# Graph attention layer, then a basis-decomposed relational graph convolution, with normalisation

A Trainium2 kernel in raw Bass, and a series of changes to it. Each change is traced through the code, then its result is given.

Edges come in 101 groups of 8 tiles, and each group's tiles fall into windows of table columns whose start is read from `first`. In the attention layer GpSimd gathers source rows into `g0`, ScalarE takes the exponential, VectorE forms `msg`, and PE sums messages and weights into PSUM, which `add0` adds to `aggT` and `denT` in `big`. A chunk loop then normalises, and the relational layer repeats the scheme with `select1`, `sel1` and `agg1`. A flag sends data that do not fit this scheme down a slower path, edge by edge. Every order between engines, and between dependent VectorE instructions, comes from counted semaphores such as `s_msg`, `s_agg`, `s_a0` and `s_sel`.

## The inputs

The reference program's inputs, by name, type and shape:

~~~text
x: float32 [3125, 128]
src: int32 [103125]
dst: int32 [103125]
edge_type_32: int32 [103125]
edge_weight1: float32 [103125, 1]
L0_gnn_W: float32 [128, 128]
L0_gnn_att_src: float32 [8, 16]
L0_gnn_att_dst: float32 [8, 16]
L0_gnn_bias: float32 [128]
L1_gnn_weight: float32 [8, 128, 128]
L1_gnn_w_comp: float32 [32, 8]
L1_gnn_loop_weight: float32 [128, 128]
L1_gnn_h_bias: float32 [128]
~~~

## The kernel

This version passes the check below. Parts that the changes do not touch are left out, as marked.

~~~python
from contextlib import ExitStack
import concourse.bass as bass
from concourse import mybir
P = 128
N, E, D, H, C, R, B = 3125, 103125, 128, 8, 16, 32, 8
TILE = 128
G = 8
NG = -(-E // (TILE * G)) // 2 * 2 + 1
T = NG * G
TT = T + 2 * G
NI = (NG - 1) // 2
W0, S0 = 32, 4
W1, S1 = 16, 2
NB = -(-N // P)
NP = NB * P
CB = 5
NC = NB // CB
CW = CB * P
ROW0 = D + H
HW = D + 2 * H
SPREAD = 60.0
EPS = 1e-5
SLOPE = 0.2
VS = 15
M2 = 32 + H
def build(nc, x, src_t, dst_t, typ_t, wgt_t, w_att, att_src, att_dst, bias0, basis,
          w_comp, w_loop, bias1, out):
    f32, i32 = mybir.dt.float32, mybir.dt.int32
    ALU, ACT, AX = mybir.AluOpType, mybir.ActivationFunctionType, mybir.AxisListType
    ctx = ExitStack()
    with ctx:
        def sb(name, shape, dt=f32):
            return ctx.enter_context(nc.sbuf_tensor(name, shape, dt))
        def sem(name):
            return ctx.enter_context(nc.semaphore(name))
        table0 = nc.dram_tensor("table0", (NP, ROW0), f32, kind="Internal").ap()
        table1 = nc.dram_tensor("table1", (NP, D), f32, kind="Internal").ap()
        coef_row = nc.dram_tensor("coef_row", (TILE, B), f32, kind="Internal").ap()
        src_i = sb("src_i", [P, TT], i32)
        dst_f = sb("dst_f", [P, TT])
        loc0 = sb("loc0", [P, TT])
        loc1 = sb("loc1", [P, TT])
        typ_f = sb("typ_f", [P, TT])
        wgt = sb("wgt", [P, TT])
        xs = sb("xs", [P, NB * D])
        h1T = sb("h1T", [P, NP])
        hwT = sb("hwT", [P, NP])
        big = sb("big", [P, B * NP])
        agg1 = big[:, :].rearrange("p (b n) -> p b n", b=B)
        aggT = big[:, 0:NP]
        denT = big[:, NP:2 * NP]
        winT = big[:, 2 * NP:3 * NP]
        dscT = big[:, 3 * NP:4 * NP]
        sscT = big[:, 4 * NP:5 * NP]
        maxT = big[:, 5 * NP:6 * NP]
        hw = big[:, 6 * NP:6 * NP + NB * HW].rearrange("p (b f) -> p b f", b=NB)
        ones = sb("ones", [P, P])
        ident = sb("ident", [P, P])
        iota_i = sb("iota_i", [P, W0], i32)
        iota = sb("iota", [P, W0])
        quad = sb("quad", [P, 4])
        head_of = sb("head_of", [P, H])
        head_to = sb("head_to", [H, P])
        pick = sb("pick", [M2, 2 * H])
        w_sb = sb("w_sb", [P, D])
        wT = sb("wT", [P, D])
        att_c = sb("att_c", [P, 2])
        att_m = sb("att_m", [P, 2 * H])
        wcat = sb("wcat", [P, HW])
        w_dd = sb("w_dd", [P, M2])
        w_ss = sb("w_ss", [P, M2])
        comp4 = sb("comp4", [P, B])
        comp_bd = sb("comp_bd", [P, 4, B])
        basis_sb = sb("basis_sb", [P, B, D])
        loop_sb = sb("loop_sb", [P, D])
        bias0_b = sb("bias0_b", [P, D])
        bias1_b = sb("bias1_b", [P, D])
        eps_t = sb("eps_t", [P, 1])
        smax = sb("smax", [M2, 1])
        smin = sb("smin", [M2, 1])
        bad = sb("bad", [P, 4])
        mark = sb("mark", [P, 6])
        flag_f = sb("flag_f", [1, 1])
        flag = sb("flag", [1, 1], i32)
        msum = sb("msum", [P, CB])
        vsum = sb("vsum", [P, CB])
        rinv = sb("rinv", [P, CB])
        rstd = sb("rstd", [P, CB])
        work = sb("work", [P, 2 * G * ROW0 + G * D + 2 * G * D])
        g0 = work[:, 0:2 * G * ROW0].rearrange("p (s t f) -> p s t f", s=2, t=G)
        msg = work[:, 2 * G * ROW0:2 * G * ROW0 + G * D].rearrange("p (t f) -> p t f", t=G)
        g1 = work[:, 0:2 * G * D].rearrange("p (s t f) -> p s t f", s=2, t=G)
        sel1 = work[:, 2 * G * ROW0:2 * G * ROW0 + 2 * G * D].rearrange("p (s t b w) -> p s t b w", s=2, t=G, b=B)
        LNW = CW
        xm = work[:, 0:LNW]
        hc = work[:, LNW:2 * LNW]
        hcT = work[:, 2 * LNW:3 * LNW]
        sq = work[:, 3 * LNW:4 * LNW]
        tmp = work[:, 4 * LNW:5 * LNW]
        stg = work[:, 5 * LNW:6 * LNW]
        xm3, hc3, hcT3, sq3, tmp3 = (v.rearrange("p (b f) -> p b f", b=CB) for v in (xm, hc, hcT, sq, tmp))
        basei = big[:, 5 * NP:5 * NP + TT].bitcast(i32)
        dst_i = big[:, 5 * NP + TT:5 * NP + 2 * TT].bitcast(i32)
        typ_i = big[:, 5 * NP + 2 * TT:5 * NP + 3 * TT].bitcast(i32)
        chk = big[:, 6 * NP + NB * HW:6 * NP + NB * HW + TT]
        gz, gm, gp = xm[0:H, 0:TILE], sq[0:H, 0:TILE], tmp[0:H, 0:TILE]
        gcb = msg.rearrange("p t f -> p (t f)")
        aggc = work[:, 0:2 * B * P].rearrange("p (s b n) -> p s b n", s=2, b=B)
        h1c = work[:, 2 * B * P:2 * B * P + 2 * P].rearrange("p (s n) -> p s n", s=2)
        outc = work[:, 2 * B * P + 2 * P:2 * B * P + 4 * P].rearrange("p (s n) -> p s n", s=2)
        first = sb("first", [1, TT], i32)
        idx = sb("idx", [P, 2, G], i32)
        oh = sb("oh", [P, 2, G, W0])
        ohT = sb("ohT", [P, 2, P])
        awin = sb("awin", [M2, 2, 4, W0])
        bdw = sb("bdw", [P, 2, 4, 2 * H])
        zt = sb("zt", [P, G, H])
        lt = sb("lt", [P, G, H])
        pt = sb("pt", [P, 2, G, H])
        oh1 = sb("oh1", [P, G, W1])
        coef = sb("coef", [P, G, B])
        dstg = sb("dstg", [H, CW])
        mstg = sb("mstg", [M2, CW])
        pself = sb("pself", [P, CB, H])
        zself = sb("zself", [P, CB, H])
        rself = sb("rself", [P, CB, H])
        ps = ctx.enter_context(nc.psum_tensor("ps", [P, 8 * 512], f32))
        def at(start, size):
            return slice(start, start + size) if isinstance(start, int) else bass.ds(start, size)
        def bank(k, cols, off=0):
            return ps[:, k * 512 + off:k * 512 + off + cols]
# ... lines 132 to 160 left out
        s_bdw = sem("s_bdw")
        s_ade = sem("s_ade")
        s_log = sem("s_log")
        s_p = sem("s_p")
        s_msg = sem("s_msg")
        s_agg = sem("s_agg")
        s_v0 = sem("s_v0")
        s_a0 = sem("s_a0")
        s_l0 = sem("s_l0")
        s_idx1 = sem("s_idx1")
# ... lines 171 to 173 left out
        s_cop = sem("s_cop")
        s_sel = sem("s_sel")
        s_agg1 = sem("s_agg1")
        s_a1 = sem("s_a1")
# ... lines 178 to 202 left out
        def groups(eng, step):
            step(0, 0, 1)
            with eng.Fori(0, NI) as i:
                step(i * 2 + 1, 1, i + 1)
                step(i * 2 + 2, 0, i + 2)
        CONST_DMAS = 11
        EDGE_DMAS = 5
        @block.sync
        def _(sp):
# ... lines 212 to 246 left out
            def store(n, s):
                sp.wait_ge(s_fo, n + 3)
                sp.dma_start(out[bass.ds(n * P, P), :] if not isinstance(n, int) else out[n * P:n * P + P, :],
                             outc[:, s, :]).then_inc(s_out[s], 16)
            with sp.Fori(0, NB // 2) as i:
# ... lines 252 to 280 left out
            nc.gpsimd.memset(aggT, 0.0).then_inc(s_gset, 1)
            nc.gpsimd.memset(denT[0:H], 0.0).then_inc(s_gset, 1)
            nc.gpsimd.memset(winT[0:M2], 0.0).then_inc(s_gset, 1)
            pool.wait_ge(s_flag, 1)
            general = pool.value_load(flag[0:1, 0:1], min_val=0, max_val=1)
            def gathers(table, g, got, staged):
                def step(gi, s, nth):
                    pool.wait_ge(staged, gi + 1)
                    pool.nop(nofuse=True)
                    for t in range(G):
                        nc.gpsimd.indirect_dma_start(
                            out=g[:, s, t, :], out_offset=None, in_=table,
                            in_offset=bass.IndirectOffsetOnAxis(ap=idx[:, s, t:t + 1], axis=0),
                        ).then_inc(got[s], 16)
                groups(pool, step)
            pool.wait_ge(s_tab0, 16 * NC)
            with pool.If(general < 1):
                gathers(table0, g0, got0, s_idx)
            pool.wait_ge(s_tab1, 16 * NC)
            with pool.If(general < 1):
                gathers(table1, g1, got1, s_idx1)
        @block.scalar
        def _(act):
            with act.Fori(0, NC) as c:
                act.wait_ge(s_var, c + 1)
                nc.scalar.activation(rstd[:], vsum[:], ACT.Sqrt, bias=eps_t[:], scale=1.0 / D).then_inc(s_sqrt, 1)
                act.wait_ge(s_hcp, c + 1)
                nc.scalar.copy(hcT, bank(0, CW)).then_inc(s_hcT, 1)
                act.wait_ge(s_prj, c + 1)
                nc.scalar.copy(hw[:, bass.ds(c * CB, CB), :],
                               ps[:, 1024:1024 + CB * 256].rearrange("p (b f) -> p b f", b=CB)[:, :, 0:HW]
                               ).then_inc(s_prjc, 1)
                act.wait_ge(s_prT, c + 1)
                nc.scalar.copy(hwT[:, bass.ds(c * CW, CW)], bank(5, CW)).then_inc(s_prTc, 1)
            act.wait_ge(s_src, 16)
            act.wait_ge(s_flag, 1)
            general = act.value_load(flag[0:1, 0:1], min_val=0, max_val=1)
            def stage(gi, s, staged):
                nc.scalar.copy(idx[:, s, :], src_i[:, at(gi * G, G)]).then_inc(staged, 1)
            def windows(gi):
                for k in range(2):
                    n0 = act.value_load(first[0:1, at(gi * G + k * S0, 1)], min_val=0, max_val=N)
                    last = nc.scalar.copy(awin[:, k, :, :],
                                          winT[0:M2, bass.ds(n0, W0)].unsqueeze(1).to_broadcast([M2, 4, W0]))
                last.then_inc(s_awin, 1)
            def transposed(gi, ready, done):
                act.wait_ge(ready, gi + 1)
                nc.scalar.copy(ohT[:].rearrange("p s e -> p (s e)"), bank(0, 2 * P)).then_inc(done, 1)
            def attention(gi, s, nth):
                act.wait_ge(s_log, gi + 1)
                nc.scalar.activation(pt[:, s], zt[:], ACT.Exp).then_inc(s_p, 1)
                windows(gi + 1)
                transposed(gi + 1, s_ohp, s_ohT)
                act.wait_ge(s_msg, gi + 1)
                stage(gi + 2, s, s_idx)
            with act.If(general < 1):
                stage(0, 0, s_idx)
                stage(1, 1, s_idx)
                act.wait_ge(s_prep, 1)
                windows(0)
                transposed(0, s_ohp, s_ohT)
                groups(act, attention)
            with act.If(general > 0):
                with act.Fori(0, T) as t:
                    act.wait_ge(s_gz, t + 1)
                    nc.scalar.activation(gp, gz, ACT.Exp).then_inc(s_gp, 1)
            act.wait_ge(s_l0, 1)
            with act.Fori(0, NC) as c:
                act.wait_ge(s_vm, c * 9 + 1)
                nc.scalar.copy(stg, aggT[:, bass.ds(c * CW, CW)]).then_inc(s_mst, 1)
                nc.scalar.copy(dstg[:], denT[0:H, bass.ds(c * CW, CW)]).then_inc(s_mst, 1)
                nc.scalar.copy(mstg[32:M2, :], winT[32:M2, bass.ds(c * CW, CW)]).then_inc(s_mst, 1)
                act.wait_ge(s_mlog, c + 1)
                nc.scalar.activation(pself[:], zself[:], ACT.Exp).then_inc(s_mp, 1)
                act.wait_ge(s_var, c + NC + 1)
                nc.scalar.activation(rstd[:], vsum[:], ACT.Sqrt, bias=eps_t[:], scale=1.0 / D).then_inc(s_sqrt, 1)
                act.wait_ge(s_h1p, c + 1)
                nc.scalar.copy(h1T[:, bass.ds(c * CW, CW)], bank(0, CW)).then_inc(s_h1T, 1)
            def relational(gi, s, nth):
                transposed(gi + 1, s_oep, s_oeT)
                act.wait_ge(s_agg1, gi + 1)
                stage(gi + 2, s, s_idx1)
            with act.If(general < 1):
                stage(0, 0, s_idx1)
                stage(1, 1, s_idx1)
                transposed(0, s_oep, s_oeT)
                groups(act, relational)
            act.wait_ge(s_l1, 1)
            def stage_block(n, s):
                act.wait_ge(s_fp, n + 1)
                nc.scalar.copy(aggc[:, s], agg1[:, :, bass.ds(n * P, P)] if not isinstance(n, int)
                               else agg1[:, :, n * P:n * P + P]).then_inc(s_fst, 1)
                nc.scalar.copy(h1c[:, s], h1T[:, bass.ds(n * P, P)] if not isinstance(n, int)
                               else h1T[:, n * P:n * P + P]).then_inc(s_fst, 1)
            with act.Fori(0, NB // 2) as i:
                stage_block(i * 2, 0)
                stage_block(i * 2 + 1, 1)
            stage_block(NB - 1, 0)
        @block.vector
        def _(dve):
            def layernorm(c, chunk):
# ... lines 382 to 444 left out
            nc.vector.tensor_reduce(out=smax[:], in_=sscT[0:M2, 0:N], axis=AX.X, op=ALU.max).then_inc(s_vset, 1)
            nc.vector.tensor_reduce(out=smin[:], in_=sscT[0:M2, 0:N], axis=AX.X, op=ALU.min).then_inc(s_vset, 1)
            dve.wait_ge(s_vset, VS + 12)
            nc.vector.tensor_scalar(out=bad[0:H, 1:2], in0=smax[0:H], scalar1=smin[0:H], scalar2=SPREAD,
                                    op0=ALU.subtract, op1=ALU.is_gt).then_inc(s_vset, 1)
            dve.wait_ge(s_pset, 3)
            nc.vector.tensor_reduce(out=flag_f[:], in_=bank(7, 2)[0:1], axis=AX.X, op=ALU.add).then_inc(s_vset, 1)
            dve.wait_ge(s_vset, VS + 14)
            nc.vector.tensor_scalar(out=flag[:], in0=flag_f[:], scalar1=0.0, scalar2=None,
                                    op0=ALU.is_gt).then_inc(s_flag, 1)
            dve.wait_ge(s_flag, 1)
            general = dve.value_load(flag[0:1, 0:1], min_val=0, max_val=1)
            with dve.If(general < 1):
                nc.vector.tensor_scalar(out=maxT[0:M2, :], in0=dscT[0:M2, :], scalar1=smax[:], scalar2=None,
                                        op0=ALU.add).then_inc(s_vset, 1)
            with dve.If(general > 0):
                nc.vector.tensor_copy(maxT[0:M2, :], sscT[0:M2, :]).then_inc(s_gv, 1)
                dve.wait_ge(s_gv, 1)
                dve.sem_clear(s_gv)
                with dve.Fori(0, T) as t:
                    with dve.Fori(0, TILE) as e:
                        u = dve.value_load(src_t[bass.ds(e, 1), bass.ds(t, 1)], min_val=0, max_val=N - 1)
                        v = dve.value_load(dst_t[bass.ds(e, 1), bass.ds(t, 1)], min_val=0, max_val=N)
                        nc.vector.tensor_tensor(out=maxT[0:M2, bass.ds(v, 1)], in0=maxT[0:M2, bass.ds(v, 1)],
                                                in1=sscT[0:M2, bass.ds(u, 1)], op=ALU.max).then_inc(s_gv, 1)
                        dve.wait_ge(s_gv, e + 1)
                        dve.nop(nofuse=True)
                    dve.sem_clear(s_gv)
                nc.vector.tensor_tensor(out=maxT[0:M2, :], in0=maxT[0:M2, :], in1=dscT[0:M2, :],
                                        op=ALU.add).then_inc(s_vset, 1)
            dve.wait_ge(s_vset, VS + 15)
            nc.vector.tensor_copy(winT[0:H, :], dscT[0:H, :])
            nc.vector.scalar_tensor_tensor(out=winT[32:M2, :], in0=maxT[32:M2, :], scalar=SLOPE, in1=maxT[32:M2, :],
                                           op0=ALU.mult, op1=ALU.max).then_inc(s_prep, 1)
            def one_hot0(gi, s):
                nc.vector.tensor_tensor(
                    out=oh[:, s], in0=loc0[:, at(gi * G, G)].unsqueeze(2).to_broadcast([P, G, W0]),
                    in1=iota[:].unsqueeze(1).to_broadcast([P, G, W0]), op=ALU.is_equal).then_inc(s_oh, 1)
            def spread0(gi):
                dve.wait_ge(s_winp, gi + 1)
                nc.vector.tensor_tensor(
                    out=bdw[:], in0=bank(1, 4 * H).rearrange("p (k h) -> p k h", k=2).unsqueeze(2)
                    .to_broadcast([P, 2, 4, 2 * H]),
                    in1=quad[:].unsqueeze(1).unsqueeze(3).to_broadcast([P, 2, 4, 2 * H]),
                    op=ALU.mult).then_inc(s_bdw, 1)
            def add0(gi, s):
                n0 = [dve.value_load(first[0:1, at(gi * G + k * S0, 1)], min_val=0, max_val=N) for k in range(2)]
                dve.wait_ge(s_agg, gi + 1)
                for k in range(2):
                    dve.wait_ge(s_a0, gi * 4 + 2 * k + 1)
                    for table, part in ((aggT[:, bass.ds(n0[k], W0)], bank(3 + s, W0, k * W0)),
                                        (denT[0:H, bass.ds(n0[k], W0)], bank(5 + s, W0, k * W0)[0:H])):
                        nc.vector.tensor_tensor(out=table, in0=table, in1=part, op=ALU.add).then_inc(s_a0, 1)
            def attention(gi, s, nth):
                ade = bank(2, 2 * 4 * 2 * H).rearrange("p (t h) -> p t h", t=G)
                dve.wait_ge(got0[s], nth * (16 * G))
                dve.wait_ge(s_ade, gi + 1)
                nc.vector.tensor_tensor(out=zt[:], in0=g0[:, s, :, D:ROW0], in1=ade[:, :, 0:H],
                                        op=ALU.add).then_inc(s_v0, 1)
                dve.wait_ge(s_v0, gi * 3 + 1)
                nc.vector.scalar_tensor_tensor(out=lt[:], in0=zt[:], scalar=SLOPE, in1=zt[:], op0=ALU.mult,
                                               op1=ALU.max).then_inc(s_v0, 1)
                dve.wait_ge(s_v0, gi * 3 + 2)
                nc.vector.tensor_tensor(out=lt[:], in0=lt[:], in1=ade[:, :, H:2 * H],
                                        op=ALU.subtract).then_inc(s_v0, 1)
                dve.wait_ge(s_v0, gi * 3 + 3)
                nc.vector.tensor_scalar(out=zt[:], in0=lt[:], scalar1=0.0, scalar2=None,
                                        op0=ALU.min).then_inc(s_log, 1)
                one_hot0(gi + 1, 1 - s)
                dve.wait_ge(s_p, gi + 1)
                nc.vector.tensor_tensor(
                    out=msg.rearrange("p t (h c) -> p t h c", h=H),
                    in0=g0[:, s, :, 0:D].rearrange("p t (h c) -> p t h c", h=H),
                    in1=pt[:, s].unsqueeze(3).to_broadcast([P, G, H, C]), op=ALU.mult).then_inc(s_msg, 1)
                spread0(gi + 1)
                if not isinstance(gi, int):
                    add0(gi - 1, 1 - s)
            with dve.If(general < 1):
                nc.vector.memset(mark[:, 5:6], 0.0).then_inc(s_a0, 1)
                one_hot0(0, 0)
                spread0(0)
                groups(dve, attention)
                add0(NG - 1, 0)
                dve.wait_ge(s_a0, 4 * NG + 1)
            with dve.If(general > 0):
                dve.wait_ge(s_prep, 1)
                nc.vector.scalar_tensor_tensor(out=maxT[0:M2, :], in0=maxT[0:M2, :], scalar=SLOPE,
                                               in1=maxT[0:M2, :], op0=ALU.mult, op1=ALU.max).then_inc(s_gv, 1)
                dve.wait_ge(s_gv, 1)
                dve.sem_clear(s_gv)
                with dve.Fori(0, T) as t:
                    with dve.Fori(0, TILE) as e:
                        u = dve.value_load(src_t[bass.ds(e, 1), bass.ds(t, 1)], min_val=0, max_val=N - 1)
                        v = dve.value_load(dst_t[bass.ds(e, 1), bass.ds(t, 1)], min_val=0, max_val=N)
                        nc.vector.tensor_tensor(out=gz[:, bass.ds(e, 1)], in0=sscT[0:H, bass.ds(u, 1)],
                                                in1=dscT[0:H, bass.ds(v, 1)], op=ALU.add)
                        nc.vector.tensor_copy(gm[:, bass.ds(e, 1)], maxT[0:H, bass.ds(v, 1)]).then_inc(s_gv, 1)
                    dve.wait_ge(s_gv, TILE)
                    nc.vector.scalar_tensor_tensor(out=gz, in0=gz, scalar=SLOPE, in1=gz, op0=ALU.mult,
                                                   op1=ALU.max).then_inc(s_gv, 1)
                    dve.wait_ge(s_gv, TILE + 1)
                    nc.vector.tensor_tensor(out=gz, in0=gz, in1=gm, op=ALU.subtract).then_inc(s_gz, 1)
                    dve.wait_ge(s_gb, t + 1)
                    dve.nop(nofuse=True)
                    dve.sem_clear(s_gv)
                    with dve.Fori(0, TILE) as e:
                        u = dve.value_load(src_t[bass.ds(e, 1), bass.ds(t, 1)], min_val=0, max_val=N - 1)
                        v = dve.value_load(dst_t[bass.ds(e, 1), bass.ds(t, 1)], min_val=0, max_val=N)
                        nc.vector.tensor_tensor(out=denT[0:H, bass.ds(v, 1)], in0=denT[0:H, bass.ds(v, 1)],
                                                in1=gp[:, bass.ds(e, 1)], op=ALU.add)
                        nc.vector.scalar_tensor_tensor(
                            out=aggT[:, bass.ds(v, 1)], in0=hwT[:, bass.ds(u, 1)], scalar=ps[:, bass.ds(e, 1)],
                            in1=aggT[:, bass.ds(v, 1)], op0=ALU.mult, op1=ALU.add).then_inc(s_gv, 1)
                        dve.wait_ge(s_gv, e + 1)
                        dve.nop(nofuse=True)
                    dve.sem_clear(s_gv)
            nc.vector.memset(mark[:, 0:1], 0.0).then_inc(s_l0, 1)
            nc.vector.memset(mark[:, 1:2], 0.0).then_inc(s_vm, 1)
            with dve.Fori(0, NC) as c:
                hwc = hw[:, bass.ds(c * CB, CB), :]
                xv = xs[:, bass.ds(c * CW, CW)].rearrange("p (b f) -> p b f", b=CB)
                shf = bank(2, CB * H).rearrange("p (b h) -> p b h", b=CB)
                den = bank(3, CB * H).rearrange("p (b h) -> p b h", b=CB)
                num = bank(4, CW).rearrange("p (b f) -> p b f", b=CB)
                base = c * 9 + 1
                nc.vector.tensor_tensor(out=zself[:], in0=hwc[:, :, D:ROW0], in1=hwc[:, :, ROW0:HW],
                                        op=ALU.add).then_inc(s_vm, 1)
                dve.wait_ge(s_vm, base + 1)
                nc.vector.scalar_tensor_tensor(out=rself[:], in0=zself[:], scalar=SLOPE, in1=zself[:], op0=ALU.mult,
                                               op1=ALU.max).then_inc(s_vm, 1)
                dve.wait_ge(s_vm, base + 2)
                dve.wait_ge(s_mtp, c + 1)
                nc.vector.tensor_tensor(out=zself[:], in0=rself[:], in1=shf, op=ALU.subtract).then_inc(s_mlog, 1)
                dve.wait_ge(s_mp, c + 1)
                nc.vector.tensor_tensor(out=rself[:], in0=pself[:], in1=den, op=ALU.add).then_inc(s_vm, 1)
                nc.vector.tensor_tensor(out=tmp3.rearrange("p b (h c) -> p b h c", h=H),
                                        in0=hwc[:, :, 0:D].rearrange("p b (h c) -> p b h c", h=H),
                                        in1=pself[:].unsqueeze(3).to_broadcast([P, CB, H, C]),
                                        op=ALU.mult).then_inc(s_vm, 1)
                dve.wait_ge(s_vm, base + 4)
                nc.vector.reciprocal(zself[:], rself[:]).then_inc(s_vm, 1)
                nc.vector.tensor_tensor(out=tmp3, in0=tmp3, in1=num, op=ALU.add).then_inc(s_vm, 1)
                dve.wait_ge(s_vm, base + 6)
                nc.vector.tensor_tensor(out=tmp3.rearrange("p b (h c) -> p b h c", h=H),
                                        in0=tmp3.rearrange("p b (h c) -> p b h c", h=H),
                                        in1=zself[:].unsqueeze(3).to_broadcast([P, CB, H, C]),
                                        op=ALU.mult).then_inc(s_vm, 1)
                nc.vector.tensor_tensor(out=xv, in0=xv, in1=bias0_b[:].unsqueeze(1).to_broadcast([P, CB, D]),
                                        op=ALU.add).then_inc(s_vm, 1)
                dve.wait_ge(s_vm, base + 8)
                nc.vector.tensor_tensor(out=xv, in0=xv, in1=tmp3, op=ALU.add).then_inc(s_vm, 1)
                dve.wait_ge(s_vm, base + 9)
                dve.nop(nofuse=True)
                layernorm(c, c + NC)
                dve.wait_ge(s_h1p, c + 1)
                dve.wait_ge(s_tab1, c * 16 + 16)
            nc.vector.memset(big[:], 0.0).then_inc(s_zero, 1)
            dve.wait_ge(s_zero, 1)
            def select1(gi, s):
                nc.vector.tensor_tensor(
                    out=oh[:, 0], in0=typ_f[:, at(gi * G, G)].unsqueeze(2).to_broadcast([P, G, R]),
                    in1=iota[:].unsqueeze(1).to_broadcast([P, G, R]), op=ALU.is_equal).then_inc(s_oe, 1)
                if not (isinstance(gi, int) and gi == 0):
                    dve.wait_ge(s_sel, gi)
                nc.vector.tensor_tensor(
                    out=oh1[:], in0=loc1[:, at(gi * G, G)].unsqueeze(2).to_broadcast([P, G, W1]),
                    in1=iota[:, 0:W1].unsqueeze(1).to_broadcast([P, G, W1]), op=ALU.is_equal).then_inc(s_v1, 1)
                dve.wait_ge(s_cop, gi + 1)
                nc.vector.tensor_tensor(
                    out=coef[:], in0=bank(1, G * B).rearrange("p (t b) -> p t b", t=G),
                    in1=wgt[:, at(gi * G, G)].unsqueeze(2).to_broadcast([P, G, B]), op=ALU.mult).then_inc(s_v1, 1)
                dve.wait_ge(s_v1, gi * 2 + 2)
                nc.vector.tensor_tensor(
                    out=sel1[:, s], in0=oh1[:].unsqueeze(2).to_broadcast([P, G, B, W1]),
                    in1=coef[:].unsqueeze(3).to_broadcast([P, G, B, W1]), op=ALU.mult).then_inc(s_sel, 1)
            def relational(gi, s, nth):
                select1(gi + 1, 1 - s)
                n0 = [dve.value_load(first[0:1, at(gi * G + k * S1, 1)], min_val=0, max_val=N)
                      for k in range(G // S1)]
                dve.wait_ge(s_agg1, gi + 1)
                for k in range(G // S1):
                    if k or not isinstance(gi, int):
                        dve.wait_ge(s_a1, gi * 4 + k)
                    table = agg1[:, :, bass.ds(n0[k], W1)]
                    nc.vector.tensor_tensor(
                        out=table, in0=table,
                        in1=bank(2 + s, B * W1, k * B * W1).rearrange("p (b w) -> p b w", b=B),
                        op=ALU.add).then_inc(s_a1, 1)
            with dve.If(general < 1):
                select1(0, 0)
                groups(dve, relational)
                dve.wait_ge(s_a1, 4 * NG)
            with dve.If(general > 0):
                with dve.Fori(0, T) as t:
                    nc.vector.tensor_tensor(out=oh[:, 0, 0, :], in0=typ_f[:, bass.ds(t, 1)].to_broadcast([P, R]),
                                            in1=iota[:], op=ALU.is_equal).then_inc(s_oe, 1)
                    dve.wait_ge(s_oep, t + 1)
                    nc.vector.tensor_copy(ohT[0:R, 0, :], bank(0, P)[0:R]).then_inc(s_oeT, 1)
                    dve.wait_ge(s_cop, t + 1)
                    nc.vector.tensor_tensor(out=coef[:, 0, :], in0=bank(1, B),
                                            in1=wgt[:, bass.ds(t, 1)].to_broadcast([P, B]),
                                            op=ALU.mult).then_inc(s_gc, 1)
                    dve.wait_ge(s_gr, t * 16 + 16)
                    dve.nop(nofuse=True)
                    with dve.Fori(0, TILE) as e:
                        u = dve.value_load(src_t[bass.ds(e, 1), bass.ds(t, 1)], min_val=0, max_val=N - 1)
                        v = dve.value_load(dst_t[bass.ds(e, 1), bass.ds(t, 1)], min_val=0, max_val=N)
                        nc.vector.scalar_tensor_tensor(
                            out=agg1[:, :, bass.ds(v, 1)].rearrange("p b o -> p (b o)"), in0=gcb[:, bass.ds(e * B, B)],
                            scalar=h1T[:, bass.ds(u, 1)],
                            in1=agg1[:, :, bass.ds(v, 1)].rearrange("p b o -> p (b o)"), op0=ALU.mult,
                            op1=ALU.add).then_inc(s_gv, 1)
                        dve.wait_ge(s_gv, e + 1)
                        dve.nop(nofuse=True)
                    dve.sem_clear(s_gv)
            nc.vector.memset(mark[:, 2:3], 0.0).then_inc(s_l1, 1)
            for k in range(2):
                nc.vector.memset(mark[:, 3 + k:4 + k], 0.0).then_inc(s_fo, 1)
            def finish(n, s, stores):
                dve.wait_ge(s_fp, n + 3)
                if stores is not None:
                    dve.wait_ge(s_out[s], stores)
                at = bass.ds(n * P, P) if not isinstance(n, int) else slice(n * P, n * P + P)
                nc.vector.scalar_tensor_tensor(out=outc[:, s, :], in0=bank(3 + s, D), scalar=0.0, in1=xs[:, at],
                                               op0=ALU.max, op1=ALU.add).then_inc(s_fo, 1)
# ... lines 670 to 676 left out
        def _(pe):
            mm, tr = nc.tensor.matmul, nc.tensor.transpose
            def cols(at, n, rows=P):
                return ps[0:rows, at:at + n]
            def blocks(src, at):
                for k in range(CB):
                    last = tr(cols(at + k * P, P), src[:, k * P:k * P + P], ident[:])
                return last
            def wide(at, w, rows):
                mm(cols(at, 512, rows), w, hcT[:, 0:512], start=True, stop=True)
                return mm(cols(at + 512, CW - 512, rows), w, hcT[:, 512:CW], start=True, stop=True)
# ... lines 688 to 708 left out
            def turn(gi, s, ready, done):
                pe.wait_ge(ready, gi + 1)
                for k in range(2):
                    last = tr(cols(k * P, P), oh[:, s, k * 4:k * 4 + 4, :].rearrange("p t w -> p (t w)"), ident[:])
                last.then_inc(done, 1)
            def window0(gi):
                pe.wait_ge(s_awin, gi + 1)
                for k in range(2):
                    last = mm(cols(512 + k * 2 * H, 2 * H), awin[:, k].rearrange("p q w -> p (q w)"), pick[:],
                              start=True, stop=True)
                last.then_inc(s_winp, 1)
            def scores0(gi):
                pe.wait_ge(s_ohT, gi + 1)
                pe.wait_ge(s_bdw, gi + 1)
                for k in range(2):
                    last = mm(cols(1024 + k * 8 * H, 8 * H), ohT[:, k, :], bdw[:, k].rearrange("p q h -> p (q h)"),
                              start=True, stop=True)
                last.then_inc(s_ade, 1)
            def attention(gi, s, nth):
                turn(gi + 1, 1 - s, s_oh, s_ohp)
                window0(gi + 1)
                pe.wait_ge(s_msg, gi + 1)
                for k in range(2):
                    for j in range(S0):
                        t = k * S0 + j
                        mm(cols((3 + s) * 512 + k * W0, W0), msg[:, t, :], oh[:, s, t, :], start=(j == 0),
                           stop=(j == S0 - 1))
                    for j in range(S0):
                        t = k * S0 + j
                        last = mm(cols((5 + s) * 512 + k * W0, W0, H), pt[:, s, t, :], oh[:, s, t, :],
                                  start=(j == 0), stop=(j == S0 - 1))
                last.then_inc(s_agg, 1)
                scores0(gi + 1)
# ... lines 742 to 761 left out
            def coefs1(gi):
                turn(gi, 0, s_oe, s_oep)
                pe.wait_ge(s_oeT, gi + 1)
                for k in range(2):
                    last = mm(cols(512 + k * 4 * B, 4 * B), ohT[:, k, :], comp_bd[:].rearrange("p q b -> p (q b)"),
                              start=True, stop=True)
                last.then_inc(s_cop, 1)
            def relational(gi, s, nth):
                coefs1(gi + 1)
                pe.wait_ge(s_sel, gi + 1)
                pe.wait_ge(got1[s], nth * (16 * G))
                for t in range(G):
                    last = mm(cols((2 + s) * 512 + t // S1 * B * W1, B * W1), g1[:, s, t, :],
                              sel1[:, s, t].rearrange("p b w -> p (b w)"), start=(t % S1 == 0),
                              stop=(t % S1 == S1 - 1))
                last.then_inc(s_agg1, 1)
# ... lines 778 to 788 left out
            def product(n, s):
                pe.wait_ge(s_fst, n * 2 + 2)
                pe.wait_ge(s_fo, n + 1)
                for b in range(B):
                    mm(cols((3 + s) * 512, D), aggc[:, s, b, :], basis_sb[:, b, :], start=(b == 0), stop=False)
                mm(cols((3 + s) * 512, D), h1c[:, s, :], loop_sb[:], start=False, stop=False)
                mm(cols((3 + s) * 512, D), ones[0:1, :], bias1_b[0:1, :], start=False, stop=True).then_inc(s_fp, 1)
# ... lines 796 to 799 left out
def kernel(x, src, dst, edge_type_32, edge_weight1, L0_gnn_W, L0_gnn_att_src, L0_gnn_att_dst, L0_gnn_bias,
# ... lines 801 to 804 left out
    def tiles(a, pad, n):
        full = np.full(n * TILE, pad, a.dtype)
        full[:E] = a.reshape(-1)
        return np.ascontiguousarray(full.reshape(n, TILE).T)
# ... lines 809 to 818 left out
    args = [nc.dram_tensor(k, v.shape, mybir.dt.from_np(v.dtype), kind="ExternalInput").ap()
            for k, v in arrays.items()]
    out = nc.dram_tensor("out", (NP, D), mybir.dt.float32, kind="ExternalOutput").ap()
# ... lines 822 to 825 left out
~~~

## The check

Each version is built for the chip and then run in the instruction-level simulator with its race detector on. The run must end, and the outputs must be finite and agree with the reference within bounds. A version can fail by a data race (a PSUM bank conflict among them), a semaphore race, a deadlock, NaN or inf, wrong values, a read of memory that it has not written, or a refusal by the build. The simulator fills memory that was never written with NaN and refuses most reads of bytes that still belong to an earlier tile.

## Change 1, to the kernel above

~~~diff
--- before.py
+++ after.py
@@ -491,7 +491,8 @@
                 n0 = [dve.value_load(first[0:1, at(gi * G + k * S0, 1)], min_val=0, max_val=N) for k in range(2)]
                 dve.wait_ge(s_agg, gi + 1)
                 for k in range(2):
-                    dve.wait_ge(s_a0, gi * 4 + 2 * k + 1)
+                    if k:
+                        dve.wait_ge(s_a0, gi * 4 + 2)
                     for table, part in ((aggT[:, bass.ds(n0[k], W0)], bank(3 + s, W0, k * W0)),
                                         (denT[0:H, bass.ds(n0[k], W0)], bank(5 + s, W0, k * W0)[0:H])):
                         nc.vector.tensor_tensor(out=table, in0=table, in1=part, op=ALU.add).then_inc(s_a0, 1)
@@ -511,6 +512,8 @@
                 nc.vector.tensor_scalar(out=zt[:], in0=lt[:], scalar1=0.0, scalar2=None,
                                         op0=ALU.min).then_inc(s_log, 1)
                 one_hot0(gi + 1, 1 - s)
+                if not isinstance(gi, int):
+                    add0(gi - 1, 1 - s)
                 dve.wait_ge(s_p, gi + 1)
                 nc.vector.tensor_tensor(
                     out=msg.rearrange("p t (h c) -> p t h c", h=H),
@@ -525,7 +528,7 @@
                 spread0(0)
                 groups(dve, attention)
                 add0(NG - 1, 0)
-                dve.wait_ge(s_a0, 4 * NG + 1)
+                dve.wait_ge(s_a0, 4 * NG)
             with dve.If(general > 0):
                 dve.wait_ge(s_prep, 1)
                 nc.vector.scalar_tensor_tensor(out=maxT[0:M2, :], in0=maxT[0:M2, :], scalar=SLOPE,
~~~

The change adds a call of `add0(gi - 1, 1 - s)` before the `s_p` wait in `attention`, drops the `s_a0` wait at `k` = 0, waits for `gi * 4 + 2` at `k` = 1, and ends on `4 * NG`. Two things are to be checked: whether each group's sums enter `aggT` and `denT` exactly once, and whether the remaining `s_a0` counts order adds to overlapping windows.

The call after `spread0(gi + 1)` stays, so a loop step now runs `add0(gi - 1, 1 - s)` twice on the same PSUM sums. With `NG` = 101, groups 0 to 99 enter `aggT` and `denT` twice and group 100 once, while `pself` enters `rself` once. The quotient is wrong, a second fault that shows only in the output.

The memset of `mark[:, 5:6]` still increments `s_a0`, so the count is 1 before the first call, `add0(0, 0)` at `gi` = 1. At `k` = 0 the `aggT` add makes it 2, the `denT` add 3. At `k` = 1 the wait asks for 2 and passes with the `denT` add open. The next `denT` add reads columns that this one writes, since 202 windows of 32 columns share 3200.

The Trainium skill (VectorE: DVE Perf Modes) says that queue order does not make a same-engine read-after-write safe. It found one intervening operation enough on the chip, and the `aggT` add is one, so here the check's rule is broken. This data race is met inside the first call, before any sum is repeated.

Verdict: it fails with a data race.

Result: the version failed with a data race.

~~~text
RaceCondition: Single-core race (core 0)
READ(big) without proper synchronization with prior op WRITE(big) which is DVE instruction #90, but this READ is only synchronized with DVE instructions through #89.
Prior Instruction I-1078 : DVE TensorTensor out=[dt.float32@big_set:R[DVE_tmp_1083][[25600, 8], [1, 32]]] in=[dt.float32@big_set:R[DVE_tmp_1083][[25600, 8], [1, 32]], dt.float32@ps_set+2560:[[4096, 8], [1, 32]]] op=AluOpType.add  update:S[s_a0]++1
Current Instruction I-1095 : DVE TensorTensor out=[dt.float32@big_set:R[DVE_tmp_1100][[25600, 8], [1, 32]]] in=[dt.float32@big_set:R[DVE_tmp_1100][[25600, 8], [1, 32]], dt.float32@ps_set+2592:[[4096, 8], [1, 32]]] op=AluOpType.add  update:S[s_a0]++1
~~~

## Change 2, to the kernel above

~~~diff
--- before.py
+++ after.py
@@ -525,7 +525,7 @@
                 spread0(0)
                 groups(dve, attention)
                 add0(NG - 1, 0)
-                dve.wait_ge(s_a0, 4 * NG + 1)
+                dve.wait_ge(s_a0, 4 * NG)
             with dve.If(general > 0):
                 dve.wait_ge(s_prep, 1)
                 nc.vector.scalar_tensor_tensor(out=maxT[0:M2, :], in0=maxT[0:M2, :], scalar=SLOPE,
~~~

The change lowers the `s_a0` count that VectorE awaits after `add0(NG - 1, 0)` from `4 * NG + 1` to `4 * NG`. Two things are to be checked: whether that count, with the increment of the `mark` memset in it, leaves no add to `denT` that a later reader can overtake, and whether `s_l0` and `s_vm` order ScalarE's copies into `stg` and `dstg` after every add.

`s_a0` receives 1 from the memset of `mark[:, 5:6]` and 4 from each of 101 `add0` calls, 405 in all. A wait for 404 covers the memset, the 400 adds of groups 0 to 99 and three adds of group 100. The waits inside `add0` still order the adds among themselves. Only the `denT` add at `k` = 1 of `add0(NG - 1, 0)` is left open. VectorE then skips the `general > 0` branch, sets `mark[:, 0:1]` and `mark[:, 1:2]`, and works on `hw`, `xs` and `zself`. `hw` starts at column 19200 of `big` and `denT` ends at 6400, so VectorE does not read the open add's columns there. Its later memset of `big` comes after waits for `s_vm` counts that instructions behind the add raise.

ScalarE copies `aggT` into `stg` and `denT` into `dstg` after `act.wait_ge(s_l0, 1)` and `act.wait_ge(s_vm, c * 9 + 1)`. For `c` = 0 these counts come from the two `mark` memsets. The Trainium skill (PSUM — Partial Sum Buffer) states that VectorE's queue is strict FIFO and that an engine's increment fires on completion. Both memsets stand behind the last add, so both copies follow every add.

Verdict: it passes the check.

Result: the version passed the check.

## Change 3, on top of change 2

~~~diff
--- before.py
+++ after.py
@@ -79,7 +79,7 @@
         smax = sb("smax", [M2, 1])
         smin = sb("smin", [M2, 1])
         bad = sb("bad", [P, 4])
-        mark = sb("mark", [P, 6])
+        mark = sb("mark", [P, 5])
         flag_f = sb("flag_f", [1, 1])
         flag = sb("flag", [1, 1], i32)
         msum = sb("msum", [P, CB])
@@ -327,9 +327,10 @@
                 act.wait_ge(ready, gi + 1)
                 nc.scalar.copy(ohT[:].rearrange("p s e -> p (s e)"), bank(0, 2 * P)).then_inc(done, 1)
             def attention(gi, s, nth):
+                act.wait_ge(s_ade, gi + 1)
+                windows(gi + 1)
                 act.wait_ge(s_log, gi + 1)
                 nc.scalar.activation(pt[:, s], zt[:], ACT.Exp).then_inc(s_p, 1)
-                windows(gi + 1)
                 transposed(gi + 1, s_ohp, s_ohT)
                 act.wait_ge(s_msg, gi + 1)
                 stage(gi + 2, s, s_idx)
@@ -491,7 +492,8 @@
                 n0 = [dve.value_load(first[0:1, at(gi * G + k * S0, 1)], min_val=0, max_val=N) for k in range(2)]
                 dve.wait_ge(s_agg, gi + 1)
                 for k in range(2):
-                    dve.wait_ge(s_a0, gi * 4 + 2 * k + 1)
+                    if k:
+                        dve.wait_ge(s_a0, gi * 4 + 2)
                     for table, part in ((aggT[:, bass.ds(n0[k], W0)], bank(3 + s, W0, k * W0)),
                                         (denT[0:H, bass.ds(n0[k], W0)], bank(5 + s, W0, k * W0)[0:H])):
                         nc.vector.tensor_tensor(out=table, in0=table, in1=part, op=ALU.add).then_inc(s_a0, 1)
@@ -511,16 +513,15 @@
                 nc.vector.tensor_scalar(out=zt[:], in0=lt[:], scalar1=0.0, scalar2=None,
                                         op0=ALU.min).then_inc(s_log, 1)
                 one_hot0(gi + 1, 1 - s)
+                if not isinstance(gi, int):
+                    add0(gi - 1, 1 - s)
                 dve.wait_ge(s_p, gi + 1)
                 nc.vector.tensor_tensor(
                     out=msg.rearrange("p t (h c) -> p t h c", h=H),
                     in0=g0[:, s, :, 0:D].rearrange("p t (h c) -> p t h c", h=H),
                     in1=pt[:, s].unsqueeze(3).to_broadcast([P, G, H, C]), op=ALU.mult).then_inc(s_msg, 1)
                 spread0(gi + 1)
-                if not isinstance(gi, int):
-                    add0(gi - 1, 1 - s)
             with dve.If(general < 1):
-                nc.vector.memset(mark[:, 5:6], 0.0).then_inc(s_a0, 1)
                 one_hot0(0, 0)
                 spread0(0)
                 groups(dve, attention)
@@ -604,8 +605,6 @@
                 nc.vector.tensor_tensor(
                     out=oh[:, 0], in0=typ_f[:, at(gi * G, G)].unsqueeze(2).to_broadcast([P, G, R]),
                     in1=iota[:].unsqueeze(1).to_broadcast([P, G, R]), op=ALU.is_equal).then_inc(s_oe, 1)
-                if not (isinstance(gi, int) and gi == 0):
-                    dve.wait_ge(s_sel, gi)
                 nc.vector.tensor_tensor(
                     out=oh1[:], in0=loc1[:, at(gi * G, G)].unsqueeze(2).to_broadcast([P, G, W1]),
                     in1=iota[:, 0:W1].unsqueeze(1).to_broadcast([P, G, W1]), op=ALU.is_equal).then_inc(s_v1, 1)
~~~

The change issues `windows(gi + 1)` after an `s_ade` wait, moves `add0` before the `s_p` wait, removes the counted `mark` memset and the `s_sel` wait, and thins the `s_a0` waits. Two things are to be checked: whether `s_ade` proves `window0(gi)` has finished reading `awin`, and whether every add to `aggT` and `denT` follows completion of earlier adds to overlapping columns.

`s_ade` reaches `gi + 1` with `scores0(gi)`, which waits for `s_bdw`. `spread0(gi)` gives that after `dve.wait_ge(s_winp, gi + 1)`, and `s_winp` rises with the last matmul of `window0(gi)`. The reads of `awin` are over.

Without the memset, `s_a0` stands at `4 * gi` before `add0(gi)`, so `gi * 4 + 2` covers both adds at `k` = 0. Those adds follow the `s_agg` wait. PE raised `s_agg` after `s_msg` reached `gi + 1`, and that product is queued behind `add0(gi - 1)`. This place holds too.

In `select1` the product into `sel1[:, s]` reads `oh1` and increments `s_sel`. The last wait of `select1(0, 0)` is for `s_v1` at 2, which covers the `oh1` comparison and the `coef` product but not that read. `relational` at `gi` = 0 starts with `select1(1, 1)`, whose `typ_f` and `oh1` comparisons follow with no wait. The new `oh1` is unordered against that read: a data race. Later groups have `s_a1` waits between. On the chip the strict FIFO queue runs the `typ_f` comparison in between, so likely only the check's rule is broken.

Verdict: it fails with a data race.

Result: the version failed with a data race.

~~~text
RaceCondition: Single-core race (core 0)
WRITE(oh1) without proper synchronization with prior op READ(oh1) which is DVE instruction #1273, but this WRITE is only synchronized with DVE instructions through #1272.
Prior Instruction I-1528 : DVE TensorTensor wait:S[s_v1]>=2 out=[dt.float32@work_set+2176:[[5248, 128], [1, 1024]]] in=[dt.float32@oh1_set:[[128, 128], [16, 8], [0, 8], [1, 16]], dt.float32@coef_set:[[64, 128], [1, 64], [0, 16]]] op=AluOpType.mult  update:S[s_sel]++1
Current Instruction I-1530 : DVE TensorTensor out=[dt.float32@oh1_set:[[128, 128], [1, 128]]] in=[dt.float32@loc1_set+8:[[824, 128], [1, 8], [0, 16]], dt.float32@iota_set:[[32, 128], [0, 8], [1, 16]]] op=AluOpType.is_equal  update:S[s_v1]++1
~~~

## Change 4, to the kernel above

~~~diff
--- before.py
+++ after.py
@@ -491,7 +491,8 @@
                 n0 = [dve.value_load(first[0:1, at(gi * G + k * S0, 1)], min_val=0, max_val=N) for k in range(2)]
                 dve.wait_ge(s_agg, gi + 1)
                 for k in range(2):
-                    dve.wait_ge(s_a0, gi * 4 + 2 * k + 1)
+                    if k:
+                        dve.wait_ge(s_a0, gi * 4 + 2)
                     for table, part in ((aggT[:, bass.ds(n0[k], W0)], bank(3 + s, W0, k * W0)),
                                         (denT[0:H, bass.ds(n0[k], W0)], bank(5 + s, W0, k * W0)[0:H])):
                         nc.vector.tensor_tensor(out=table, in0=table, in1=part, op=ALU.add).then_inc(s_a0, 1)
~~~

The change removes the `s_a0` wait at `k` = 0 in `add0` and makes the one at `k` = 1 wait for `gi * 4 + 2`. Two things are to be checked: whether that count, with the `mark` memset in it, covers both adds at `k` = 0, and whether `add0(NG - 1, 0)` starts only after the adds of the `add0` call before it have finished.

The first `add0` call is `add0(0, 0)` at `gi` = 1, and the memset of `mark[:, 5:6]` has made `s_a0` 1. The `aggT` add at `k` = 0 makes it 2 and the `denT` add 3. At `k` = 1 the wait for `gi * 4 + 2` asks for 2, so the `denT` add may still be open. The next `denT` add reads windows that overlap it, because 202 windows of 32 columns share 3200. This is a data race in the first call.

`add0(99, 1)` ends `attention` at `gi` = 100, and `add0(NG - 1, 0)` follows at once. Its `s_agg` wait for 101 rests on `s_msg`, raised by a product queued ahead of `add0(99, 1)`. The last `s_a0` wait, for 398, covers the memset, 396 adds and one `aggT` add. The adds at `k` = 1 are unproven: a second fault, met only after the loop.

In both cases an add to the other table runs in between. The Trainium skill (VectorE: DVE Perf Modes) found one intervening operation enough on the chip, so the check's rule is what breaks.

Verdict: it fails with a data race.

Result: the version failed with a data race.

~~~text
RaceCondition: Single-core race (core 0)
READ(big) without proper synchronization with prior op WRITE(big) which is DVE instruction #92, but this READ is only synchronized with DVE instructions through #91.
Prior Instruction I-1084 : DVE TensorTensor out=[dt.float32@big_set:R[DVE_tmp_1089][[25600, 8], [1, 32]]] in=[dt.float32@big_set:R[DVE_tmp_1089][[25600, 8], [1, 32]], dt.float32@ps_set+2560:[[4096, 8], [1, 32]]] op=AluOpType.add  update:S[s_a0]++1
Current Instruction I-1101 : DVE TensorTensor out=[dt.float32@big_set:R[DVE_tmp_1106][[25600, 8], [1, 32]]] in=[dt.float32@big_set:R[DVE_tmp_1106][[25600, 8], [1, 32]], dt.float32@ps_set+2592:[[4096, 8], [1, 32]]] op=AluOpType.add  update:S[s_a0]++1
~~~
